# A change to a kernel

A Trainium2 kernel in raw Bass. Each change is traced through the code before it is run; then its result is given, and at the end why.

## The inputs

From the reference program:

~~~python
kernel_name = 'mk_early_fusion_d1_tok_img768_r4_aaea8b'
~~~

The reference program's inputs, by name, type and shape:

~~~text
x: float32 [8, 3, 96, 96]
txt: float32 [8, 128, 192]
L0_tok_proj_w: float32 [192, 768]
L0_tok_proj_b: float32 [192]
L0_tok_pos_embed: float32 [1, 36, 192]
L0_attn_e: float32 [2, 512, 192]
L0_attn_p: float32 [2, 512, 192]
L0_attn_ln_w: float32 [192]
L0_attn_W_qk: float32 [12, 192]
L0_attn_W_o: float32 [192, 2304]
L0_attn_wte: float32 [50257, 192]
L0_ffn_ln_w: float32 [192]
L0_ffn_w_router: float32 [192, 16]
L0_ffn_wi: float32 [16, 192, 768]
L0_ffn_wo: float32 [16, 768, 192]
~~~

## The kernel

This version passes the check below. Parts that the changes do not touch are left out, as marked.

~~~python
import numpy as np
import concourse.bass as bass
from concourse import mybir
from contextlib import ExitStack
NBATCH, SEQ, EMB, HEADS = 8, 164, 192, 12
IMG = 36
EF = 2 * IMG
SA = 128
SB = SEQ - SA
EC = 96
E0, E1 = 128, EMB - 128
HB = 3
# ... lines 13 to 23 left out
WR = 14
WCHUNKS = VOCAB // 128 // WR
WTAIL = VOCAB - 128 * WR * WCHUNKS
WBUF = 4
WPLAIN = 6
# ... lines 29 to 49 left out
def program(nc, patches, projw, projb, pos, txtA, txtB, txtBp, wqk, lnw, lnc, wte, wo_attn,
# ... lines 51 to 57 left out
    with ctx:
# ... lines 59 to 62 left out
        def sem(name):
            return ctx.enter_context(nc.semaphore(name))
# ... lines 65 to 90 left out
        rinv = sb("rinv", [128, 16])
        oTA, oTB = sb("oTA", [128, WCH, SA]), sb("oTB", [128, WCH, NBATCH * SB])
        wbuf = sb("wbuf", [128, 2 * WR * EMB])
        WIN, WON = 2 * FC * 128, FC * EMB
        wx = [sb(f"wx{q}", [128, WIN + WON]) for q in range(NSLOT)]
        wi_sb = [w[0:EC, 0:WIN].rearrange("p (k c m) -> p k c m", k=2, c=FC) for w in wx]
        wo_x = [w[:, WIN:WIN + WON].rearrange("p (c e) -> p c e", c=FC) for w in wx]
        wchunk = [wbuf[:, 0:WR * EMB], wbuf[:, WR * EMB:2 * WR * EMB], wx[2][:, :], wx[3][:, :]]
        wtail = sb("wtail", [WTAIL, EMB])
        HALF = WR // 2 * EMB
        plain = [wx[0][:, h * HALF:(h + 1) * HALF] for h in range(2)]
        psums = wx[1][:, 0:2 * WPLAIN * EMB]
        WSC = EMB // (NBATCH - 2)
        cS, cN = sb("cS", [128, EMB]), sb("cN", [128, EMB])
        pat_sb = wx[0][:, 0:6 * NBATCH * IMG].rearrange("p (k n) -> p k n", k=6)
        pw_sb = wx[1][:, (WPLAIN + 1) * EMB:(WPLAIN + 7) * EMB].rearrange("p (k e) -> p k e", k=6)
        paf = PA[:, :, :].rearrange("p h s -> p (h s)")
        embT = wx[0][0:EC, 6 * NBATCH * IMG:8 * NBATCH * IMG].rearrange("p (k n) -> p k n", k=2)
        posb, pbb = cS[0:IMG, :], cN[0:IMG, :]
        st6 = sb("st6", [128, 2, NBATCH, 6])
        mv = sb("mv", [128, 2, NBATCH, 2])
        nT = wbuf[0:EC, 0:2 * SLOTS * 128].rearrange("p (k n) -> p k n", k=2)
        pay = sb("pay", [128, SLOTS, DW])
        payf = pay[:, :, :].rearrange("p j w -> p (j w)")
        mat32 = payf[:, 0:NMAT * 128]
        norm, base = pay[:, :, D_X:D_X + EMB], pay[:, :, D_BASE:D_BASE + EMB]
        drow = H[:, :, :]
        xb = [Awf[0:T, q * DW:(q + 1) * DW] for q in range(XBUF)]
        ysb = [paf[0:T, p * EMB:(p + 1) * EMB] for p in range(2)]
        yrow = [sb(f"yrow{p}", [T, 1], i32) for p in range(2)]
        xT = paf[0:EC, 2 * EMB:2 * EMB + 2 * T].rearrange("p (k n) -> p k n", k=2)
        hT = Awf[:, XBUF * DW:XBUF * DW + FC * T].rearrange("p (c n) -> p c n", c=FC)
        fst = sb("fst", [128, SLOTS, 6])
        fmv = sb("fmv", [128, SLOTS, 2])
        var = sb("var", [128, 2, SLOTS])
        rsq, nwt = sb("rsq", [128, 2, SLOTS]), sb("nwt", [128, 2, SLOTS])
        rsq1, nmb, nmc = (sb(n, [128, SLOTS]) for n in ("rsq1", "nmb", "nmc"))
        lmax, lidx, lsm, kept, drop, posF, dropF = (sb(n, [128, SLOTS]) for n in
            ("lmax", "lidx", "lsm", "kept", "drop", "posF", "dropF"))
        lg, lx = (sb(n, [128, SLOTS, EXP]) for n in ("lg", "lx"))
        l1, l2 = (wbuf[:, 2 * SLOTS * 128 + i * SLOTS * EXP:2 * SLOTS * 128 + (i + 1) * SLOTS * EXP].rearrange("p (j x) -> p j x", j=SLOTS)
                  for i in range(2))
        oh, kp = sb("oh", [128, SLOTS, EXP], bf16), sb("kp", [128, SLOTS, EXP], bf16)
        capI, capF, cum, first = sb("capI", [128, 2, EXP], i32), sb("capF", [128, 2, EXP]), sb("cum", [128, 2, EXP]), sb("first", [128, 2, EXP])
        oneX = sb("oneX", [128, EXP])
        capB, shift = sb("capB", [128, EXP]), sb("shift", [128, EXP])
        bex, beC = sb("bex", [128, 2 * EXP]), sb("beC", [128, 1])
        beI = sb("beI", [1, MAXB + 4], i32)
        nbI = sb("nbI", [1, 2], i32)
        posI, dropI = sb("posI", [128, SLOTS], i32), sb("dropI", [128, SLOTS], i32)
        avg = sb("avg", [128, 2])
        zeros = sb("zeros", [128, DW])
        ln96, one = sb("ln96", [EC, 2]), sb("one", [128, 1])
        mhalf = sb("mhalf", [128, 32])
        wsum = sb("wsum", [128, EMB])
        nwz = sb("nwz", [128, 2, NBATCH])
        bS = [pb("bS0"), pb("bS1")]
        bT = [pb("bT0"), pb("bT1")]
        bO = [pb("bO0"), pb("bO1")]
        bE = pb("bE")
        bJ = pb("bJ")
        cst_in, cst2_in, mat_in, pat_in, txt_in, hb_in, pos_in, w_in, late_in, wo_in = (sem(n) for n in
# ... lines 153 to 158 stand in the diff
        z_ready, v_ready, aw_ready, aw0_ready, awB0_ready = (sem(n) for n in ("z_ready", "v_ready", "aw_ready", "aw0_ready", "awB0_ready"))
        ws_ready, pat2_in = sem("ws_ready"), sem("pat2_in")
        bf_ready, mat_ready = sem("bf_ready"), sem("mat_ready")
        score_ready, max_ready, exp_ready, rn_ready, p_ready = (sem(n) for n in
            ("score_ready", "max_ready", "exp_ready", "rn_ready", "p_ready"))
        t_ready, t_used = sem("t_ready"), sem("t_used")
        o_ready, o_used, e_ready, e_used = (sem(n) for n in ("o_ready", "o_used", "e_ready", "e_used"))
        j_ready, j_used, jb_ready = sem("j_ready"), sem("j_used"), sem("jb_ready")
        acc_ready, avg_sum, avg_ready, c_ready, c_used = (sem(n) for n in ("acc_ready", "avg_sum", "avg_ready", "c_ready", "c_used"))
        tl_used, vl_ready, vz_ready = (sem(n) for n in ("tl_used", "vl_ready", "vz_ready"))
        rinv_ready, w2_ready = sem("rinv_ready"), sem("w2_ready")
        var_ready, pow_ready, basepar_ready, base_ready = (sem(n) for n in ("var_ready", "pow_ready", "basepar_ready", "base_ready"))
        norm_ready, nT_sum, nT_ready, lg_ready, le_ready, lx_ready = (sem(n) for n in
            ("norm_ready", "nT_sum", "nT_ready", "lg_ready", "le_ready", "lx_ready"))
        oh_ready, rank_ready, kp_ready, grank_ready, pos_ready, tab_ready = (sem(n) for n in
            ("oh_ready", "rank_ready", "kp_ready", "grank_ready", "pos_ready", "tab_ready"))
        jb_used, hc_ready = sem("jb_used"), sem("hc_ready")
        be_ready, be_row = sem("be_ready"), sem("be_row")
        ohz_ready, zero_ready, zero_done, scattered = sem("ohz_ready"), sem("zero_ready"), sem("zero_done"), sem("scattered")
        wi_in, wox_in = ([sem(f"{n}{p}") for p in range(NSLOT)] for n in ("wi_in", "wox_in"))
        x_in = [sem(f"x_in{q}") for q in range(XBUF)]
        xT_sum, xT_ready = sem("xT_sum"), sem("xT_ready")
        h0_sum, h1_sum, h0_ready, h1_ready, y_sum, y_ready = (sem(n) for n in
            ("h0_sum", "h1_sum", "h0_ready", "h1_ready", "y_sum", "y_ready"))
        y_out = [sem(f"y_out{p}") for p in range(2)]
        drop_ready, drop_out, pool_seq, ones_ready = (sem(n) for n in ("drop_ready", "drop_out", "pool_seq", "ones_ready"))
        wr_ready, cen_ready, rp_ready = (sem(n) for n in ("wr_ready", "cen_ready", "rp_ready"))
        even_stored, odd_stored = sem("even_stored"), sem("odd_stored")
        def is0(b):
            return isinstance(b, int) and b == 0
        def slot_loads(s):
            return 16 * len(range(s + WBUF, WCHUNKS - WPLAIN, WBUF))
        def count_blocks(eng):
            eng.wait_ge(tab_ready, 1)
            return eng.value_load(nbI[0:1, 0:1], min_val=EXP, max_val=MAXB)
        def for_blocks(eng, nb, step):
            for q in range(XBUF):
                step(0, q)
            with eng.Fori(1, EXP // XBUF) as i:
                for q in range(XBUF):
                    step(i, q)
            with eng.If(EXP < nb):
                with eng.Fori(EXP // XBUF, (MAXB + XBUF - 1) // XBUF) as i:
                    for q in range(XBUF):
                        with eng.If(i * XBUF + q < nb):
                            step(i, q)
        def rows(eng, b, q):
            eng.dma_start(xb[q], xd[ds(b * T, T), :]).then_inc(x_in[q], 16)
        JBANK = (bO[0], bO[1], bO[0])
        def pt_round(q, x, bank):
            if q < 3:
                return PTA[x][:, 4 * q:4 * q + 4, :], bank[:, 0:4 * SA].rearrange("p (h s) -> p h s", h=4)
            if q == 3:
                return PTB0[x][:, :, :], bank[:, 0:HEADS * SB].rearrange("p (h s) -> p h s", h=HEADS)
            return PTB1[x][0:SB, :, :], bank[0:SB, 0:HEADS * SB].rearrange("p (h s) -> p h s", h=HEADS)
        def o_round(b, g):
            if g < 3:
                return oTA[:, 4 * g:4 * g + 4, :], bO[g % 2][:, 0:4 * SA].rearrange("p (h s) -> p h s", h=4)
            return oTB[:, 0:HEADS, ds(b * SB, SB)], bO[1][:, 0:HEADS * SB].rearrange("p (h s) -> p h s", h=HEADS)
        def e_round(b, g):
            if g < 3:
                return oTA[:, HEADS + 2 * g:HEADS + 2 * g + 2, :], bE[:, 0:2 * SA].rearrange("p (h s) -> p h s", h=2)
            return oTB[:, HEADS:WCH, ds(b * SB, SB)], bE[:, 0:6 * SB].rearrange("p (h s) -> p h s", h=6)
        wv = wte[0:128 * WR * WCHUNKS, :].rearrange("(p c r) e -> p c (r e)", p=128, c=WCHUNKS)
        block = ctx.enter_context(nc.Block())
        SPR = 5
        TPB = 6
        LAST = NBATCH - 1
        BANK = (1, 0, 0, 1, 0)
        def t_before(b, q):
            if q == "z":
                return TPB * b + 3
            return TPB * b + 1 + q + (q >= 2 and not (isinstance(b, int) and b == LAST))
        @block.sync
        def _(sp):
            def plain_loads(sp):
                sp.wait_ge(tok_ready, 5)
                for n in range(WPLAIN):
                    for h in range(2):
                        if n:
                            sp.wait_ge(plain_used, 4 * n - 2 + 2 * h)
                        sp.dma_start(plain[h], wv[:, WCHUNKS - WPLAIN + n, h * HALF:(h + 1) * HALF]).then_inc(plain_in[h], 16)
            for part, arrived in ((slice(0, 3), pat_in), (slice(3, 6), pat2_in)):
                sp.dma_start(pw_sb[:, part, :], projw[:, part, :]).then_inc(arrived, 16)
                sp.dma_start(pat_sb[:, part, :], patches[:, part, :]).then_inc(arrived, 16)
            for p0, p1 in ((IMG, 116), (116, 128)):
                sp.dma_start(H[p0:p1, 0:NBATCH, :], txtA[p0 - IMG:p1 - IMG]).then_inc(txt_in, 16)
            sp.dma_start(H[0:BP, NBATCH:SLOTS, :], txtBp).then_inc(late_in, 16)
            sp.wait_ge(cst_in, 16)
            sp.wait_ge(hb_in, 16)
            sp.wait_ge(pos_in, 32)
            sp.wait_ge(w_in, 32)
            sp.wait_ge(txt_in, 32)
            for s in range(2):
                sp.dma_start(wchunk[s], wv[:, s, :]).then_inc(wte_first[s], 16)
            sp.dma_start(wo_sb[:, :, :], wo_attn).then_inc(wo_in, 16)
            for s in range(2, WBUF):
                sp.dma_start(wchunk[s], wv[:, s, :]).then_inc(wte_first[s], 16)
            sp.dma_start(cst2[:], cst2_d[:, 0:C_MAT]).then_inc(cst2_in, 16)
            sp.dma_start(wtail[:], wte[VOCAB - WTAIL:VOCAB, :]).then_inc(wtail_in, 16)
            plain_loads(sp)
# ... lines 260 to 265 stand in the diff
                             zeros[0:T, :].unsqueeze(1).to_broadcast([T, ZB, DW])).then_inc(zero_done, 16)
            def weights(e, q):
                sp.dma_start(wi_sb[q], wi[ds(e, 1)].rearrange("x p k c m -> (x p) k c m")).then_inc(wi_in[q], 16)
                sp.dma_start(wo_x[q], wo[ds(e, 1)].rearrange("x p c e -> (x p) c e")).then_inc(wox_in[q], 16)
            sp.wait_ge(acc_ready, 1)
            for q in range(NSLOT):
                weights(q, q)
            sp.wait_ge(scattered, 16 * SLOTS)
            for q in range(XBUF - 1):
                rows(sp, q, q)
            nb = count_blocks(sp)
            def block_loads(i, q, extra):
                b = i * XBUF + q
                if extra:
                    with sp.If(b + NSLOT < nb):
                        e = sp.value_load(beI[0:1, ds(b + NSLOT - EXP, 1)], min_val=0, max_val=EXP - 1)
                        sp.wait_ge(y_sum, b + 1)
                        weights(e, q)
                else:
                    sp.wait_ge(y_sum, b + 1)
                    weights(b + NSLOT, q)
            for q in range(XBUF):
                block_loads(0, q, False)
            with sp.Fori(1, EXP // XBUF - 1) as i:
                for q in range(XBUF):
                    block_loads(i, q, False)
            for q in range(XBUF - 1):
                block_loads(EXP // XBUF - 1, q, True)
            with sp.If(EXP < nb):
                block_loads(EXP // XBUF - 1, XBUF - 1, True)
                with sp.Fori(EXP // XBUF, (MAXB + XBUF - 1) // XBUF) as i:
                    for q in range(XBUF):
                        with sp.If(i * XBUF + q + 1 < nb):
                            block_loads(i, q, True)
            sp.wait_ge(y_out[0], (nb + 1) // 2 * 16)
            sp.sem_inc(even_stored, 1)
            sp.wait_ge(y_out[1], nb // 2 * 16)
            sp.sem_inc(odd_stored, 1)
            sp.wait_ge(drop_out, 16 * SLOTS)
        @block.gpsimd
        def _(pool):
            nc.gpsimd.memset(mhalf[:], -0.5).then_inc(pool_step, 1)
            nc.gpsimd.memset(oh[:, :, :], 0.0).then_inc(ohz_ready, 1)
            nc.gpsimd.memset(kp[:, :, :], 0.0).then_inc(ohz_ready, 1)
            for v in vB:
                nc.gpsimd.memset(v[:, :].bitcast(f32), 0.0).then_inc(vz_ready, 1)
            nc.gpsimd.memset(zB[:, :], 0.0).then_inc(vz_ready, 1)
            for t in PTB1:
                nc.gpsimd.memset(t[:, :, :].rearrange("p h s -> p (h s)").bitcast(f32), 0.0).then_inc(vz_ready, 1)
            for v in vA:
                for c in (E0, E0 + 2 * E1):
                    nc.gpsimd.memset(v[:, c:c + E1].bitcast(f32), 0.0).then_inc(vz_ready, 1)
            nc.gpsimd.memset(zeros[:], 0.0).then_inc(pool_step, 1)
            pool.wait_ge(pool_step, 2)
            nc.gpsimd.memset(zeros[:, D_ROW:D_ROW + 1], float(BIG)).then_inc(zero_ready, 1)
            def rsqrt(y, x, k):
                pool.wait_ge(var_ready, k)
                nc.gpsimd.tensor_tensor(y, x, mhalf[0:y.shape[0], 0:x.shape[1] * x.shape[2]].rearrange("p (a b) -> p a b", a=2),
                                        ALU.pow).then_inc(pow_ready, 1)
            for b in range(2):
                rsqrt(rstd[:, :, b:b + 1], nmr[:, :, b:b + 1], b + 1)
            def weigh(b, n, ks, gs=range(4)):
                pool.wait_ge(t_used, n)
                for g in gs:
                    hs, ss, dst = (slice(4 * g, 4 * g + 4), slice(0, SA), AwA) if g < 3 else (slice(0, HEADS), slice(SA, SEQ), AwB)
                    for k in ks:
                        o = dst[:, k, hs, :]
                        nc.gpsimd.tensor_tensor(o, zT[:, k, ss].unsqueeze(1).to_broadcast(list(o.shape)),
                                                w2[:, k, hs].unsqueeze(2).to_broadcast(list(o.shape)),
                                                ALU.mult).then_inc(aw_ready, 1)
            def add_wte(c):
                s, before = c % WBUF, c // WBUF
                if before == 1:
                    pool.wait_ge(wte_first[s], 16)
                else:
# ... lines 341 to 346 stand in the diff
                    if r < 3:
                        t, q = PA[:, 4 * r:4 * r + 4, :], rn[:, 4 * r:4 * r + 4]
                    else:
                        q0 = 2 * (r - 3)
                        t, q = PB[:, q0:q0 + 2, :], rn[0:HB * SB, 12 + q0:14 + q0]
                    nc.gpsimd.tensor_tensor(t, t, q.unsqueeze(2).to_broadcast(list(t.shape)), ALU.mult).then_inc(p_ready, 1)
            pool.wait_ge(w2_ready, 1)
            weigh(0, 1, (1,))
# ... lines 355 to 384 stand in the diff
                n = 128 if ORD[j] < NBATCH else BP
                nc.gpsimd.indirect_dma_start(out=xd[:, :], out_offset=bass.IndirectOffsetOnAxis(ap=posI[0:n, j:j + 1], axis=0),
                                             in_=pay[0:n, j, :], in_offset=None, bounds_check=XROWS - 1,
                                             oob_is_err=False).then_inc(scattered, 16)
            def to_out(rows, idx, s):
                nc.gpsimd.indirect_dma_start(out=out[:, :], out_offset=bass.IndirectOffsetOnAxis(ap=idx, axis=0),
                                             in_=rows, in_offset=None, bounds_check=TOK - 1, oob_is_err=False).then_inc(s, 16)
            pool.wait_ge(zero_done, 16 * (XROWS // (ZB * T)))
            n0 = STAGE[0][1]
            pool.wait_ge(pos_ready, 1)
            pool.wait_ge(rp_ready, 1)
            for j in range(n0):
                pool.wait_ge(cen_ready, j + 1)
                pool.wait_ge(base_ready, j + 1)
                scatter(j)
                if j == 0:
                    ffn_rsqrt(1)
                elif j == 4:
                    ffn_rsqrt(2)
            pool.wait_ge(pos_ready, 2)
            pool.wait_ge(rp_ready, 2)
            for j in range(n0, SLOTS):
                pool.wait_ge(cen_ready, j + 1)
                pool.wait_ge(base_ready, j + 1)
                scatter(j)
            nb = count_blocks(pool)
            def block_step(i, q):
                pool.wait_ge(y_ready, i * XBUF + q + 1)
                pool.sem_inc(pool_seq, 1)
                to_out(ysb[q % 2], yrow[q % 2][:, 0:1], y_out[q % 2])
            def drops(j):
                if j == 0:
                    pool.wait_ge(drop_ready, 1)
                n = 128 if ORD[j] < NBATCH else BP
                to_out(drow[0:n, ORD[j], :], dropI[0:n, j:j + 1], drop_out)
            for b in range(EXP):
                block_step(b // XBUF, b % XBUF)
                if 2 <= b < 2 + SLOTS:
                    drops(b - 2)
            with pool.If(EXP < nb):
                with pool.Fori(EXP // XBUF, (MAXB + XBUF - 1) // XBUF) as i:
                    for q in range(XBUF):
                        with pool.If(i * XBUF + q < nb):
                            block_step(i, q)
        @block.scalar
        def _(act):
            act.dma_start(cst[:], cst_d).then_inc(cst_in, 16)
            for dst, src in ((w2[:], wqk), (ln96[:], lnw)):
                act.dma_start(dst, src).then_inc(w_in, 16)
            for dst, src in ((posb, pos), (pbb, projb)):
                act.dma_start(dst, src).then_inc(pos_in, 16)
            act.dma_start(hB[:], txtB).then_inc(hb_in, 16)
            act.wait_ge(cst_in, 16)
            nc.scalar.activation(idb[:], ident, ACT.Copy).then_inc(bf_ready, 1)
            nc.scalar.activation(maskA[:], cst[:, C_MA:C_MA + SA], ACT.Copy).then_inc(bf_ready, 1)
            nc.scalar.activation(maskB[:], cst[:, C_MB:C_MB + SEQ], ACT.Copy).then_inc(bf_ready, 1)
            act.wait_ge(pat2_in, 32)
            for dst, src in ((lncol[:], lnc), (flnb[:], flnw), (wr_sb[:], wrt)):
                act.dma_start(dst, src).then_inc(late_in, 16)
            with nc.allow_non_contiguous_dma(reason="one column of 192 weights"):
                act.dma_start(flc[:], flnw[0:1, :].rearrange("o (k p) -> p (o k)", k=2)).then_inc(late_in, 16)
            def emb_copy(k):
# ... lines 447 to 484 left out
            def iteration(b, more=True):
                t_copy(b, 0)
                t_copy(b, 1)
                if more:
                    zt_copy(t_before(b, "z") + 1, 1)
                exps(b, range(3, SPR))
                o_copy(b, 0)
                t_copy(b, 2)
                o_copy(b, 1)
                o_copy(b, 2)
                t_copy(b, 3)
                if more:
                    exps(b + 1, (0,))
                t_copy(b, 4)
                if more:
                    exps(b + 1, (1,))
                o_copy(b, 3)
                if more:
                    values(b + 1)
                    exps(b + 1, (2,))
# ... lines 505 to 517 left out
            iteration(0)
            with act.Fori(1, LAST - 1) as b:
                iteration(b)
# ... lines 521 to 616 left out
        def _(dve):
            chain = [0]
            def link(ins):
                chain[0] += 1
                ins.then_inc(dve_step, 1)
                dve.wait_ge(dve_step, chain[0])
# ... lines 623 to 654 left out
                link(last)
                nc.vector.tensor_scalar(nmr[:, :, b0:b1], mv[:, :, b0:b1, 1], 1.0 + eps, eps * eps, ALU.mult, ALU.add).then_inc(var_ready, 1)
            def factors(b0, b1, k):
                x, y, t = nmr[:, :, b0:b1], rstd[:, :, b0:b1], nwz[:, :, b0:b1]
                dve.wait_ge(pow_ready, k)
                newton(x, y, t)
                link(nc.vector.scalar_tensor_tensor(x, mv[:, :, b0:b1, 0], -1.0, y, ALU.mult, ALU.mult))
            dve.wait_ge(txt_in, 32)
            for b in range(2):
                add_patches(b)
                row_sums(b, b + 1)
                variances(b, b + 1)
            dve.wait_ge(w_in, 16 * 2)
            link(nc.vector.tensor_tensor(w2[:, :, :], w2[:, :, :], ln96[:, :].unsqueeze(2).to_broadcast([EC, 2, HEADS]), ALU.mult))
            link(nc.vector.tensor_tensor(w2[:, :, :], w2[:, :, :], w2[:, :, :], ALU.mult))
            nc.vector.tensor_scalar(w2[:, :, :], w2[:, :, :], float(EMB) ** -0.5, None, ALU.mult).then_inc(w2_ready, 1)
            factors(0, 1, 1)
            def z(b):
                nc.vector.tensor_scalar(zA[:, :], H[:, ds(b, 1), :].rearrange("p b e -> p (b e)"), rstd[:, 0, ds(b, 1)],
                                        nmr[:, 0, ds(b, 1)], ALU.mult, ALU.add).then_inc(z_ready, 1)
                nc.vector.tensor_scalar(zB[0:SB, :], hB[:, ds(b, 1), :].rearrange("p b e -> p (b e)"), rstd[0:SB, 1, ds(b, 1)],
                                        nmr[0:SB, 1, ds(b, 1)], ALU.mult, ALU.add).then_inc(z_ready, 1)
            def row_max(b, r):
                dve.wait_ge(score_ready, SPR * b + r + 1)
                if r < 3:
                    nc.vector.tensor_reduce(negmax[:, 4 * r:4 * r + 4], bS[r % 2][:, :].rearrange("p (h s) -> p h s", h=4),
                                            X, ALU.max, negate=True).then_inc(max_ready, 1)
                else:
                    q = 12 + 2 * (r - 3)
                    nc.vector.tensor_reduce(negmax[0:HB * SB, q:q + 2], bS[r % 2][0:HB * SB, 0:2 * SEQ].rearrange("p (h s) -> p h s", h=2),
                                            X, ALU.max, negate=True).then_inc(max_ready, 1)
            def row_factor(b, r):
                dve.wait_ge(exp_ready, SPR * b + r + 1)
                n, q0, q1, c = (128, 4 * r, 4 * r + 4, C_NA) if r < 3 else (HB * SB, 6 + 2 * r, 8 + 2 * r, C_NB)
                nc.vector.reciprocal(rinv[0:n, q0:q1], lsum[0:n, q0:q1]).then_inc(rinv_ready, 1)
                dve.wait_ge(rinv_ready, SPR * b + r + 1)
                nc.vector.tensor_scalar(rn[0:n, q0:q1], rinv[0:n, q0:q1], cst[0:n, c:c + 1], None, ALU.mult).then_inc(rn_ready, 1)
            def t_low(b, q):
                dve.wait_ge(t_used, t_before(b, q) + 1)
                dst, src = pt_round(q, 1, bT[BANK[q]])
                nc.vector.tensor_tensor(dst, src, pt_round(q, 0, bT[0])[0], ALU.subtract).then_inc(tl_used, 1)
            def e_copy(b, g):
                dve.wait_ge(e_ready, 4 * b + g + 1)
                dst, src = e_round(b, g)
                nc.vector.tensor_scalar(dst, src, lncol[:, 1:2], None, ALU.mult).then_inc(e_used, 1)
            def value_low(b):
                dve.wait_ge(v_ready, 2 * (b + 1))
                for v, z, n in ((vA, zA, 128), (vB, zB, SB)):
                    nc.vector.tensor_tensor(v[1][0:n, 0:E0], z[0:n, 0:E0], v[0][0:n, 0:E0], ALU.subtract)
                    part = slice(E0 + E1, E0 + 2 * E1)
                    nc.vector.tensor_tensor(v[1][0:n, part], z[0:n, E0:EMB], v[0][0:n, part], ALU.subtract).then_inc(vl_ready, 1)
                dve.wait_ge(vl_ready, 2 * (b + 1))
            def plain_sum(b, k):
                h = k // 2
                dve.wait_ge(plain_in[h], 16 * (b + 1))
                q = slice(k % 2 * EMB // 2, (k % 2 + 1) * EMB // 2)
                nc.vector.tensor_reduce(psums.rearrange("p (n e) -> p n e", e=EMB)[:, ds(2 * b + h, 1), q].rearrange("p n e -> p (n e)"),
                                        plain[h].rearrange("p (r e) -> p e r", e=EMB)[:, q, :], X, ALU.add).then_inc(plain_used, 1)
            def wo_sum(i):
                c = ds(i * WSC, WSC)
                nc.vector.tensor_reduce(ws[:, 0, c], wo_sb[:, 0:HEADS, c].rearrange("p h e -> p e h"), X, ALU.add)
# ... lines 716 to 734 stand in the diff
                nc.vector.tensor_tensor(chunk_rows(w, 0, 1), chunk_rows(w, 0, 1), chunk_rows(w, 1, 2), ALU.add)
                link(nc.vector.tensor_tensor(chunk_rows(w, 2, 3), chunk_rows(w, 2, 3), chunk_rows(w, 6, 7), ALU.add))
                link(nc.vector.tensor_tensor(wsum[:, :], chunk_rows(w, 0, 1), chunk_rows(w, 2, 3), ALU.add))
                nc.vector.tensor_tensor(wsum[0:WTAIL, :], wsum[0:WTAIL, :], wtail[:, :], ALU.add).then_inc(acc_ready, 1)
            def residual_b(i):
                dve.wait_ge(jb_ready, i + 1)
                j = NBATCH + i
                nc.vector.tensor_tensor(H[0:BP, j, :], JBANK[i][0:BP, 0:EMB], H[0:BP, j, :], ALU.add).then_inc(jb_used, 1)
                dve.wait_ge(jb_used, i + 1)
            def residual(b):
                dve.wait_ge(j_ready, b + 1)
                row = H[:, ds(b, 1), :].rearrange("p b e -> p (b e)")
                nc.vector.tensor_tensor(row, bJ[:, 0:EMB], row, ALU.add).then_inc(j_used, 1)
            dve.wait_ge(vz_ready, 3)
            z(0)
            dve.wait_ge(t_used, 1)
            nc.vector.tensor_tensor(AwB[:, 0, :, :], zT[:, 0, SA:SEQ].unsqueeze(1).to_broadcast([EC, HEADS, SB]),
                                    w2[:, 0, :].unsqueeze(2).to_broadcast([EC, HEADS, SB]), ALU.mult).then_inc(awB0_ready, 1)
            factors(1, 2, 2)
            row_max(0, 0)
            for j in range(2, 5):
                add_patches(j)
            row_factor(0, 0)
            row_max(0, 1)
            row_sums(2, NBATCH)
            row_factor(0, 1)
            row_max(0, 2)
            value_low(0)
            dve.wait_ge(t_ready, 1)
            z(1)
            row_factor(0, 2)
            def b_rows(b):
                row_max(b, 3)
                row_max(b, 4)
                row_factor(b, 3)
                row_factor(b, 4)
            def iteration(b):
                t_low(b, 0)
                t_low(b, 1)
                b_rows(b)
                e_copy(b, 0)
                t_low(b, 2)
                e_copy(b, 1)
                e_copy(b, 2)
                if is0(b):
                    variances(2, NBATCH)
                if not is0(b):
                    plain_sum(b, 0)
                row_max(b + 1, 0)
                if is0(b):
                    plain_sum(b, 0)
                plain_sum(b, 1)
                t_low(b, 3)
                row_factor(b + 1, 0)
                t_low(b, 4)
                row_max(b + 1, 1)
                plain_sum(b, 2)
                e_copy(b, 3)
                row_factor(b + 1, 1)
                value_low(b + 1)
                dve.wait_ge(t_ready, t_before(b, "z") + 1)
                if is0(b):
                    factors(2, NBATCH, 3)
                z(b + 2)
                row_max(b + 1, 2)
                plain_sum(b, 3)
                row_factor(b + 1, 2)
                if not is0(b):
                    wo_sum(b - 1)
                residual(b)
            iteration(0)
# ... lines 806 to 809 left out
            with dve.Fori(1, NBATCH - 2) as b:
                iteration(b)
# ... lines 812 to 873 left out
                                        ALU.mult).then_inc(le_ready, 1)
            def probability(B):
                if B:
                    dve.wait_ge(lx_ready, 3)
                else:
                    dve.wait_ge(lx_ready, 1)
                    link(nc.vector.tensor_reduce(part(lsm, B), part(lx, B), X, ALU.add))
                nc.vector.reciprocal(pay[:, STAGE[B][0]:STAGE[B][1], D_RP], part(lsm, B)).then_inc(rp_ready, 1)
            def homes(B):
                link(nc.vector.tensor_scalar(part(drop, B), part(lidx, B), float(T), float(BIG + EXP * T), ALU.mult, ALU.add))
            def keep(B):
                (k0, k1), s = STAGE[B], STAGE[B][1] - STAGE[B][0]
                dve.wait_ge(oh_ready, B + 1)
                dve.wait_ge(rank_ready, B + 1)
                nc.vector.scalar_tensor_tensor(part(kp, B), bS[1][:, (SLOTS + k0) * EXP:(SLOTS + k1) * EXP].rearrange("p (j x) -> p j x", j=s),
                                               float(CAP), part(oh, B), ALU.is_lt, ALU.mult).then_inc(kp_ready, 1)
                dve.wait_ge(kp_ready, B + 1)
            def place(B):
                (k0, k1), s = STAGE[B], STAGE[B][1] - STAGE[B][0]
                n, bc = 128, [128, s, EXP]
                dve.wait_ge(grank_ready, B + 1)
                gk = bT[0][:, k0 * EXP:k1 * EXP].rearrange("p (j x) -> p j x", j=s)
                cnt = bT[0][:, SLOTS * EXP:(SLOTS + 1) * EXP]
                link(nc.vector.tensor_scalar(capI[:, B, :], cnt, float(T - 1), float(DIV), ALU.add, ALU.mult))
                link(nc.vector.tensor_scalar(capI[:, B, :], capI[:, B, :], 20, None, ALU.logical_shift_right))
                link(nc.vector.tensor_scalar(capF[:, B, :], capI[:, B, :], float(T), float(T), ALU.mult, ALU.max))
                if B:
                    link(nc.vector.tensor_tensor(capB[:, :], capF[:, 1, :], capF[:, 0, :], ALU.subtract))
                else:
                    link(nc.vector.tensor_scalar(capB[:, :], capF[:, 0, :], -float(T), None, ALU.add))
                link(nc.vector.tensor_tensor_scan(cum[:, B, :], oneX[:, :], capB[:, :], cum[:, 0, EXP - 1:EXP] if B else 0.0,
                                                  ALU.mult, ALU.add))
                link(nc.vector.tensor_tensor(first[:, B, :], cum[:, B, :], capF[:, B, :], ALU.subtract))
                if B:
                    link(nc.vector.tensor_tensor(first[:, 1, :], first[:, 1, :], shift[:, :], ALU.add))
                else:
                    link(nc.vector.scalar_tensor_tensor(first[:, 0, :], cst2[:, C_EM:C_EM + EXP], -float(T), first[:, 0, :],
                                                        ALU.mult, ALU.add))
                t, u = part(l1, B), part(l2, B)
                link(nc.vector.scalar_tensor_tensor(t, gk, float(T), first[0:n, 0, :].unsqueeze(1).to_broadcast(bc),
                                                    ALU.is_ge, ALU.mult))
                link(nc.vector.tensor_tensor(u, gk, t, ALU.add))
                if B:
                    link(nc.vector.tensor_tensor(t, gk, capF[0:n, 0, :].unsqueeze(1).to_broadcast(bc), ALU.is_ge))
                    link(nc.vector.tensor_tensor(t, t, first[0:n, 1, :].unsqueeze(1).to_broadcast(bc), ALU.mult))
                    link(nc.vector.tensor_tensor(u, u, t, ALU.add))
                link(nc.vector.scalar_tensor_tensor(u, u, -float(BIG), part(kp, B), ALU.add, ALU.mult))
                link(nc.vector.tensor_reduce(part(posF, B), u, X, ALU.add))
                probability(B)
                nc.vector.tensor_tensor(part(posI, B), part(drop, B), part(posF, B), ALU.add).then_inc(pos_ready, 1)
                if not B:
                    link(nc.vector.scalar_tensor_tensor(shift[:, :], cst2[:, C_EM:C_EM + EXP], -float(T), first[:, 0, :],
                                                        ALU.mult, ALU.subtract))
            b = NBATCH - 2
            t_low(b, 0)
            t_low(b, 1)
            row_max(b, 3)
            row_max(b, 4)
            row_factor(b, 3)
            row_factor(b, 4)
            e_copy(b, 0)
            t_low(b, 2)
# ... lines 936 to 946 stand in the diff
            mean()
            t_low(b, 3)
            row_factor(LAST, 0)
            mean_rows()
            t_low(b, 4)
            dve.wait_ge(ohz_ready, 3)
            mean_text()
            row_max(LAST, 1)
            row_stats(0, 4)
            e_copy(b, 3)
            row_factor(LAST, 1)
            value_low(LAST)
            row_stats(4, 8)
            row_max(LAST, 2)
            row_factor(LAST, 2)
            residual(b)
            t_low(LAST, 0)
            t_low(LAST, 1)
            row_max(LAST, 3)
            row_max(LAST, 4)
            dve.wait_ge(j_used, LAST)
            row_stats(8, 9)
            row_factor(LAST, 3)
            row_factor(LAST, 4)
            e_copy(LAST, 0)
            t_low(LAST, 2)
            variance(0)
            e_copy(LAST, 1)
            e_copy(LAST, 2)
            t_low(LAST, 3)
            t_low(LAST, 4)
            dve.wait_ge(cst2_in, 16)
            dve.wait_ge(mat_ready, 1)
            nc.vector.tensor_copy(pay[:, :, D_ROW], cst2[:, C_ROW:C_ROW + SLOTS])
            routed(0)
            row_scales(0)
            exponents()
            base_factors(0)
            keep(0)
            homes(0)
            place(0)
            e_copy(LAST, 3)
            residual(LAST)
            dve.wait_ge(j_used, NBATCH)
            row_stats(9, 10)
            variance(1)
            row_scales(1)
            base_factors(1)
            residual_b(2)
            row_stats(10, 11)
            variance(2)
            routed(1)
            row_scales(2)
            keep(1)
            base_factors(2)
            homes(1)
            place(1)
            link(nc.vector.tensor_tensor(bex[:, :], cum[:, :, :].rearrange("p t x -> p (t x)"),
                                         cst2[:, C_BI:C_BI + 1].to_broadcast([128, 2 * EXP]), ALU.is_le))
            nc.vector.tensor_reduce(beC[:, :], bex[:, :], X, ALU.add).then_inc(be_ready, 1)
            dve.wait_ge(be_row, 1)
            link(nc.vector.tensor_copy(beI[:, 0:MAXB], bS[0][0:1, 0:MAXB]))
# ... lines 1009 to 1042 left out
        def _(pe):
# ... lines 1044 to 1237 left out
            def iteration(b, final=False):
                start(b)
                pe.wait_ge(tl_used, 5 * b + 1)
                if is0(b):
                    pe.wait_ge(tok_added, 5)
                z_transpose(b + 1, 1)
                p_transpose(b, 2)
                value(b, 0)
                value(b, 1)
                value(b, 2)
                if final:
                    project_b(0)
                    project_b(1)
                pe.wait_ge(t_used, t_before(b, "z") + 1)
                score(b + 1, 0)
                p_transpose(b, 3)
                if final:
                    wte_mean()
                project(b, 0, 4)
                if final:
                    mean_projected()
                p_transpose(b, 4)
                score(b + 1, 1)
                if final:
                    h_transpose(0)
                    pe.wait_ge(jb_used, 2)
                value(b, 3)
                if final:
                    h_transpose(1)
                project(b, 4, 10)
                if final:
                    h_transpose(2)
                score(b + 1, 2)
                if final:
                    h_transpose(3)
                project(b, 10, WCH)
            iteration(0)
            with pe.Fori(1, LAST - 1) as b:
                iteration(b)
            iteration(LAST - 1, True)
# ... lines 1278 to 1420 left out
    txt, cut = a["txt"], SA - IMG
# ... lines 1422 to 1446 left out
~~~

## The check

Each version is built for the chip and then run in the instruction-level simulator with its race detector on. The run must end, and the outputs must be finite and agree with the reference within bounds. A version can fail by a data race, a semaphore race, a deadlock, NaN or inf, wrong values, a read of memory that it has not written, or a refusal by the build. The simulator fills memory that was never written with NaN and refuses most reads of bytes that still belong to an earlier tile.

## Change 1, to the kernel above

~~~diff
--- before.py
+++ after.py
@@ -153,6 +153,7 @@
             ("cst_in", "cst2_in", "mat_in", "pat_in", "txt_in", "hb_in", "pos_in", "w_in", "late_in", "wo_in"))
         wte_in = [sem(f"wte_in{i}") for i in range(WBUF)]
         wte_first = [sem(f"wte_first{i}") for i in range(WBUF)]
+        fold_in = sem("fold_in")
         plain_in, plain_used = [sem(f"plain_in{h}") for h in range(2)], sem("plain_used")
         wtail_in, wte_added, dve_step, pool_step = (sem(n) for n in ("wtail_in", "wte_added", "dve_step", "pool_step"))
         emb_ready, embT_ready, tok_ready, tok_added = (sem(n) for n in ("emb_ready", "embT_ready", "tok_ready", "tok_added"))
@@ -260,6 +261,7 @@
             sp.dma_start(mat32, cst2_d[:, C_MAT:NCST2]).then_inc(mat_in, 16)
             for s in range(WBUF):
                 sp.wait_ge(wte_in[s], slot_loads(s))
+            sp.wait_ge(fold_in, 16 * 3)
             sp.wait_ge(zero_ready, 1)
             for n in range(XROWS // (ZB * T)):
                 sp.dma_start(xd[n * ZB * T:(n + 1) * ZB * T, :].rearrange("(p n) e -> p n e", n=ZB),
@@ -341,6 +343,13 @@
                     pool.wait_ge(wte_in[s], 16 * (before - 1))
                 pool.dma_start(wchunk[s], wv[:, c, :], accum_op=ALU.add,
                                max_dma_last_dim=WR * EMB * 4 // 2).then_inc(wte_in[s], 16)
+            def fold(s, t, before):
+                for w in (s, t):
+                    pool.wait_ge(wte_in[w], slot_loads(w))
+                if before:
+                    pool.wait_ge(fold_in, 16 * before)
+                pool.dma_start(wchunk[s], wchunk[t], accum_op=ALU.add,
+                               max_dma_last_dim=WR * EMB * 4 // 2).then_inc(fold_in, 16)
             def normalise(b, rounds=range(SPR)):
                 for r in rounds:
                     pool.wait_ge(rn_ready, SPR * b + r + 1)
@@ -355,30 +364,36 @@
             add_wte(WBUF)
             add_wte(WBUF + 1)
             normalise(0, range(3))
-            def iteration(b, chunks=()):
+            def iteration(b, chunks=(), folds=False):
                 n = t_before(b, "z") + 1
                 weigh(b + 1, n, (0, 1), (0,))
                 normalise(b, range(3, SPR))
                 weigh(b + 1, n, (0, 1), (1,))
                 for c in chunks[0:1]:
                     add_wte(c)
+                if folds:
+                    fold(2, 3, 0)
                 weigh(b + 1, n, (0, 1), (2,))
                 normalise(b + 1, (0,))
                 if is0(b):
                     rsqrt(rstd[:, :, 2:NBATCH], nmr[:, :, 2:NBATCH], 3)
                 for c in chunks[1:2]:
                     add_wte(c)
+                if folds:
+                    fold(0, 1, 0)
                 normalise(b + 1, (1,))
                 weigh(b + 1, n, (0, 1), (3,))
                 for c in chunks[2:3]:
                     add_wte(c)
+                if folds:
+                    fold(0, 2, 2)
                 normalise(b + 1, (2,))
             def ffn_rsqrt(g):
                 k0, k1 = GROUPS[g]
                 rsqrt(rsq[:, :, k0:k1], var[:, :, k0:k1], 4 + g)
             for b in range(NBATCH - 2):
                 iteration(b, range(WBUF + 2 + 16 * b // 6, WBUF + 2 + 16 * (b + 1) // 6))
-            iteration(NBATCH - 2)
+            iteration(NBATCH - 2, (), True)
             normalise(LAST, range(3, SPR))
             ffn_rsqrt(0)
             def scatter(j):
@@ -716,19 +731,15 @@
                 nc.vector.tensor_reduce(ws[:, 1, c], wo_sb[:, HEADS:WCH, c].rearrange("p h e -> p e h"), X, ALU.add).then_inc(ws_ready, 1)
             def chunk_rows(t, r0, r1):
                 return t[:, r0 * EMB:r1 * EMB]
-            def slot_add(s, t):
-                for w in (s, t):
-                    dve.wait_ge(wte_in[w], slot_loads(w))
-                for r in (0, WR // 2):
-                    a, b = (chunk_rows(wchunk[w], r, r + WR // 2) for w in (s, t))
-                    last = nc.vector.tensor_tensor(a, a, b, ALU.add)
-                link(last)
+            def plain_total():
+                dve.wait_ge(plain_used, 4 * WPLAIN)
+                p = psums
+                link(nc.vector.tensor_tensor(chunk_rows(p, 0, 6), chunk_rows(p, 0, 6), chunk_rows(p, 6, 12), ALU.add))
+                link(nc.vector.tensor_tensor(chunk_rows(p, 0, 3), chunk_rows(p, 0, 3), chunk_rows(p, 3, 6), ALU.add))
             def table_total():
-                dve.wait_ge(plain_used, 4 * WPLAIN)
                 dve.wait_ge(wtail_in, 16)
                 w, p = wchunk[0], psums
-                link(nc.vector.tensor_tensor(chunk_rows(p, 0, 6), chunk_rows(p, 0, 6), chunk_rows(p, 6, 12), ALU.add))
-                nc.vector.tensor_tensor(chunk_rows(p, 0, 3), chunk_rows(p, 0, 3), chunk_rows(p, 3, 6), ALU.add)
+                dve.wait_ge(fold_in, 16 * 3)
                 link(nc.vector.tensor_tensor(chunk_rows(w, 0, 7), chunk_rows(w, 0, 7), chunk_rows(w, 7, 14), ALU.add))
                 link(nc.vector.tensor_tensor(chunk_rows(w, 0, 3), chunk_rows(w, 0, 3), chunk_rows(p, 0, 3), ALU.add))
                 link(nc.vector.tensor_tensor(chunk_rows(w, 0, 3), chunk_rows(w, 0, 3), chunk_rows(w, 3, 6), ALU.add))
@@ -936,11 +947,9 @@
             wo_sum(NBATCH - 3)
             e_copy(b, 1)
             e_copy(b, 2)
-            slot_add(2, 3)
-            slot_add(0, 1)
-            slot_add(0, 2)
+            plain_total()
+            table_total()
             residual_b(0)
-            table_total()
             residual_b(1)
             row_max(LAST, 0)
             centred_router()
~~~

### Trace

1. The hunks, in order.
 - Hunk 1 adds the semaphore `fold_in`.
 - Hunk 2 makes SP wait `fold_in` >= 48 before the zero fill of `xd`.
 - Hunk 3 adds `fold(s, t, before)` on GpSimd, an accumulating DMA from `wchunk[t]` into `wchunk[s]`.
 - Hunk 4 places `fold(2, 3, 0)`, `fold(0, 1, 0)` and `fold(0, 2, 2)` in the GpSimd `iteration`, active only for `iteration(NBATCH - 2, (), True)`, that is b = 6.
 - Hunk 5 removes `slot_add` on VectorE, adds `plain_total`, and has `table_total` wait `fold_in` >= 48.
 - Hunk 6 calls `plain_total()` and `table_total()` before `residual_b(0)`.

2. Shapes of the fold. `WR * EMB` = 14 * 192 = 2688, so `wchunk[0]` and `wchunk[1]` are [128, 2688]. `wchunk[2]` and `wchunk[3]` are the whole of `wx[2]` and `wx[3]`, with `WIN + WON` = 256 FC + 192 FC = 448 FC columns. `FC` is left out, but the old `slot_add` read rows 0 to 14 of every one of these slots, and `add_wte` writes WR * EMB columns into `wchunk[s]` for s = 2 and 3, so the widths have to be 2688. Both sides are fp32 with no cast. The Trainium skill's DMA page ties accumulation to SWDGE, that is to GpSimd, and the fold is issued there.

3. Does a fold start before the slot's loads have landed? The GpSimd loop adds chunks 6 to 21, after `add_wte(4)` and `add_wte(5)`: the bounds 16 * b // 6 are 0, 2, 5, 8, 10, 13, 16, at most three per trip. Taking 22 as the end of the added range, `slot_loads` is 80, 80, 64, 64 for slots 0 to 3. The fold waits exactly these on both slots. `wte_first` was waited on by the same queue at each slot's first add. The same DMA page warns that an accumulate reads its destination and writes it later, so an earlier accumulate into those bytes must be waited for; `pool.wait_ge(wte_in[w], slot_loads(w))` does that for both operands.

4. Do the folds race with each other on the shared `fold_in`? `fold(2, 3, 0)` writes slot 2 and `fold(0, 1, 0)` writes slot 0: disjoint bytes. The third reads slot 2 and writes slot 0 after `pool.wait_ge(fold_in, 16 * before)` with before = 2, that is 32. Only two DMAs can have incremented by then, so 32 needs the full count of both. The final 48 needs all three. Neither value can be reached by a partial mix.

5. Removed waits. `slot_add` held VectorE's waits on `wte_in`; `fold_in` >= 48 now implies them through the folds. `plain_used` >= 24 moved to `plain_total`, and the second reduction there gained a `link`, so `chunk_rows(p, 0, 3)` is complete before `table_total` reads it.

6. Now the order on the two queues at the end. GpSimd in `iteration(6, (), True)` runs: `weigh(7, n, (0, 1), (0,))`, `normalise(6, range(3, 5))`, `weigh(..., (1,))`, `fold(2, 3, 0)`, `weigh(..., (2,))`, `normalise(7, (0,))`, `fold(0, 1, 0)`, `normalise(7, (1,))`, `weigh(..., (3,))`, `fold(0, 2, 2)`, `normalise(7, (2,))`. Here n = `t_before(6, "z") + 1` = 6 * 6 + 3 + 1 = 40.

7. What does `normalise(7, (0,))` need? It executes `pool.wait_ge(rn_ready, SPR * b + r + 1)` with b = 7, r = 0: `rn_ready` >= 36. The printed increment of `rn_ready` is in `row_factor`, on VectorE, once per call. Batches 0 to 6 supply 35: `iteration(5)` on VectorE issues rounds 0, 1, 2 of batch 6, and the tail's `row_factor(b, 3)` and `row_factor(b, 4)` with b = 6 finish it. So 36 comes from `row_factor(LAST, 0)`.

8. Where is `row_factor(LAST, 0)` on VectorE? The tail after the change reads: `wo_sum(NBATCH - 3)`, `e_copy(b, 1)`, `e_copy(b, 2)`, `plain_total()`, `table_total()`, `residual_b(0)`, `residual_b(1)`, `row_max(LAST, 0)`, `centred_router()`, `mean()`, `t_low(b, 3)`, `row_factor(LAST, 0)`. It stands after `table_total()`, which stops at `dve.wait_ge(fold_in, 16 * 3)`.

9. Semaphore values by hand. On GpSimd, `normalise(6, (3, 4))` passes with `rn_ready` = 34 and 35. `fold(2, 3, 0)` is issued and brings `fold_in` to 16. Then GpSimd stops at `rn_ready` >= 36 with the value at 35. VectorE stops at `fold_in` >= 48 with the value at 16. Each wait stands in front of the instruction the other needs.

10. Can another path break the cycle? `fold_in` is incremented only inside `fold`, and the other two folds come after the blocked wait on the same queue; waits are taken in program order there. No earlier VectorE line of the tail gives round 0 of batch 7: the `Fori(1, NBATCH - 2)` ends at b = 5, whose `row_factor(b + 1, ...)` reaches only batch 6. An increment of `rn_ready` by ScalarE or TensorE is not in any printed line, and the indexing of five per batch leaves no room for one. Before the change, `slot_add` needed only `wte_in`, which was complete from GpSimd's trip b = 5, so no cycle existed.

11. Remaining places. SP's wait on `fold_in` >= 48 comes after `plain_loads` and would then never end either, so `zero_done` and every later scatter stay blocked. `table_total` also holds back `acc_ready`, on which SP's weight loads depend.

12. Weighing. The DMA operands and the count of `fold_in` hold up. The fault is the two-queue cycle: VectorE's `table_total()` waits for folds that GpSimd places after `normalise(7, (0,))` and `normalise(7, (1,))`, which wait for `row_factor(LAST, 0)` and `(LAST, 1)` later on VectorE. It does not depend on timing, so the run is expected to stop in a deadlock.

Verdict before the run: it deadlocks (chance of passing: 3 in 100).

### Result

The version deadlocked.

~~~text
DeadlockException: Deadlock detected!
simulate(): machine quiescent with 27 timeline(s) still parked — deadlock:
  core 0 I-100: parked on SemWait { wait: SyncWait { sync_type: semaphore, id: 118, ant_name: Some("fold_in"), wait_mode: sem_ge_imm, wait_value: Some(48), wait_reg: None }, receive_overhead_ns: 0 }
  core 0 I-1166: parked on SemWait { wait: SyncWait { sync_type: semaphore, id: 140, ant_name: Some("max_ready"), wait_mode: sem_ge_imm, wait_value: Some(36), wait_reg: None }, receive_overhead_ns: 8 }
  core 0 I-1893: parked on SemWait { wait: SyncWait { sync_type: semaphore, id: 118, ant_name: Some("fold_in"), wait_mode: sem_ge_imm, wait_value: Some(48), wait_reg: None }, receive_overhead_ns: 7 }
[cut]
~~~

## Trying a fix

Steps 6 to 10 found it: I-100 and I-1893 hold at `fold_in` >= 48, and `max_ready` >= 36 likely awaits `row_max(LAST, 0)`; the message is cut. All three folds must precede `normalise(b + 1, (0,))`; this keeps the early `table_total()`.

~~~diff
--- before.py
+++ after.py
@@ -374,5 +374,8 @@
                 if folds:
                     fold(2, 3, 0)
+                    fold(0, 1, 0)
                 weigh(b + 1, n, (0, 1), (2,))
+                if folds:
+                    fold(0, 2, 2)
                 normalise(b + 1, (0,))
                 if is0(b):
@@ -380,12 +383,8 @@
                 for c in chunks[1:2]:
                     add_wte(c)
-                if folds:
-                    fold(0, 1, 0)
                 normalise(b + 1, (1,))
                 weigh(b + 1, n, (0, 1), (3,))
                 for c in chunks[2:3]:
                     add_wte(c)
-                if folds:
-                    fold(0, 2, 2)
                 normalise(b + 1, (2,))
             def ffn_rsqrt(g):
~~~

GpSimd now needs only `t_used` >= 40 and `rn_ready` up to 35 before the last fold, and VectorE supplies its share before `table_total()`. `fold_in` then reaches 48 and `row_factor(LAST, 0)` can run. The counts and operands are unchanged. The remaining risk is a race or a wrong value that the deadlock hid, such as in the accumulating copy between two SBUF slots; the printed waits cover its operands. Chance of passing: 80 in 100.

The patched version passed the check.

The run confirms that the patched order ends with values within bounds; it was not run on a chip. The patch cures the fault and keeps the early `table_total()`. The forecast's "needs only" is false: `fold` also waits for `wte_in` 80 and 64, and the last one for `fold_in` 32. That ScalarE awaits `row_max(LAST, 0)` rests on left-out lines. In exchange, GpSimd's wait for `fold_in` 32 now stands ahead of `normalise(7, (0,))` and `(1,)`.

## Why change 1 failed

The rule comes from the code: each engine meets its waits in program order, so a wait may not stand ahead of an increment on which the other engine's matching increment depends. In the first kernel `slot_add` waited only for `wte_in`, whose adds were all issued by GpSimd's trip b = 5, ahead of every `normalise` of batch 7. A chip would hang too (not run).

The trace in hindsight. The forecast was right. Steps 7 to 9 decided it and hold. The recount agrees: 80, 80, 64, 64 for `slot_loads`, n = 40, `plain_used` 24. Step 2 takes the width 2688 for slots 2 and 3 without `FC`, step 3 takes 22 as the end of the range without `WCHUNKS`, and step 10 takes it that no left-out line increments `rn_ready`. The result shows two parked waits for `fold_in` 48, which fit steps 8 and 11; the GpSimd wait of step 9 is not among the lines that the cut message shows. The trace named no second fault, and the patched version keeps the same folds, operands and counts in a different order.

To carry over. When work moves from one engine's queue to another's and the old engine now waits for it, list every wait ahead of the moved work on the new queue. Then check that none needs, directly or through a third engine, an increment that the old engine issues only after its new wait.
